# A change to a kernel

A Trainium2 kernel in raw Bass. Each change is traced through the code before it is run; then its result is given, and at the end why.

## The inputs

From the reference program:

~~~python
kernel_name = 'mk_dlrm_tower_d1_rec_r8_d1d704'
~~~

The reference program's inputs, by name, type and shape:

~~~text
dense_ctx: float32 [1024, 16]
ids: int32 [1024, 39]
tbl_0: float32 [1250, 16]
tbl_1: float32 [12500, 16]
tbl_2: float32 [1250, 16]
tbl_3: float32 [12500, 16]
tbl_4: float32 [12500, 16]
tbl_5: float32 [12500, 16]
tbl_6: float32 [125000, 16]
tbl_7: float32 [1000, 16]
tbl_8: float32 [1250, 16]
tbl_9: float32 [12500, 16]
tbl_10: float32 [1000, 16]
tbl_11: float32 [1000, 16]
tbl_12: float32 [125000, 16]
tbl_13: float32 [1250, 16]
tbl_14: float32 [12500, 16]
tbl_15: float32 [125000, 16]
tbl_16: float32 [12500, 16]
tbl_17: float32 [1250, 16]
tbl_18: float32 [12500, 16]
tbl_19: float32 [1000, 16]
tbl_20: float32 [12500, 16]
tbl_21: float32 [1250, 16]
tbl_22: float32 [125000, 16]
tbl_23: float32 [1000, 16]
tbl_24: float32 [1250, 16]
tbl_25: float32 [125000, 16]
tbl_26: float32 [1250, 16]
tbl_27: float32 [12500, 16]
tbl_28: float32 [12500, 16]
tbl_29: float32 [125000, 16]
tbl_30: float32 [12500, 16]
tbl_31: float32 [12500, 16]
tbl_32: float32 [12500, 16]
tbl_33: float32 [1000, 16]
tbl_34: float32 [1250, 16]
tbl_35: float32 [1000, 16]
tbl_36: float32 [1250, 16]
tbl_37: float32 [1250, 16]
tbl_38: float32 [12500, 16]
W_top1: float32 [272, 512]
b_top1: float32 [512]
W_top2: float32 [512, 256]
b_top2: float32 [256]
W_top3: float32 [256, 1]
L0_rec_W1: float32 [128, 39, 39]
L0_rec_b1: float32 [128]
L0_rec_W2: float32 [128, 128, 39]
L0_rec_b2: float32 [128]
~~~

## The kernel

This version passes the check below. Parts that the changes do not touch are left out, as marked.

~~~python
import itertools
from contextlib import ExitStack
import numpy as np
import concourse.bass as bass
from concourse import mybir
from concourse.alu_op_type import AluOpType as ALU
ACT = mybir.ActivationFunctionType
F32 = mybir.dt.float32
F32R = mybir.dt.float32r
I32 = mybir.dt.int32
P = 128
B, M, D = 1024, 39, 16
S = 128
CTX = 16
F1, F2 = 512, 256
BT = 32
Q = P // BT
DT = D // Q
N = DT * P
TILES = B // BT
PAIRS = 2 * TILES
LOOKUPS = -(-M // Q)
LOOKED = 8
SOON = 4
SHIFTS = (M + 1) // 2
ZP = 15
K1 = P
C1 = -(-(SHIFTS * M - ZP) // K1)
SPLIT = (0, 1, 2, 3, 4, 5)
ZH, ZW, ZL = 2 * M, 96, 112
ONE_H, ONE_L = ZH + ZP, ZW + ZP
MB = 4
MA = 12
MD = M - MA
D_BANKS = -(-MD // MB)
A_BANKS = -(-MA // MB)
D_LAST = 5
ORDER = "DDADDADDAD"
EARLY = 1
LATE = 4
SLOTS = len(ORDER)
TILE_SLOTS = 2 * SLOTS
RING = 3
assert ORDER.count("D") == D_BANKS and ORDER.count("A") == A_BANKS
BK_ACC1, BK_T = 6, 7
STT_PER_PAIR = 2 * MD + 2
ACT_PER_PAIR = 2 * MA
ADDS_PER_PAIR = A_BANKS + 3
LAST_ADDS = 4
LOOKUPS_FIRST, LOOKUPS_NEXT = 3 * LOOKUPS, 5
FIRST_TILES = 2
GROUPS = ((0, 512), (512, 960), (960, 1024))
def fields(kind, j):
    if kind == "D":
        return range(MB * j, min(MB * j + MB, MD))
    if kind == "L":
        return range(MB * (D_LAST + j), min(MB * (D_LAST + j) + MB, MD))
    return range(MD + MB * j, min(MD + MB * j + MB, M))
def d_banks(p):
    return D_LAST if p == PAIRS - 1 else D_BANKS
# ... lines 61 to 76 left out
BANK_SLOTS = bank_order()
BANKS = [bank for banks in BANK_SLOTS for bank in banks]
NTH = {bank: n for n, bank in enumerate(BANKS)}
LAST_BANKS = [2 * (n % RING) + sub for n in range(len(BANKS) - 3, len(BANKS)) for sub in range(2)]
TAIL_1, TAIL_2, TAIL_3 = (BK_ACC1, *LAST_BANKS[0:3]), LAST_BANKS[3:5], LAST_BANKS[5]
def stt_count(p, j):
    return p * STT_PER_PAIR + 2 * sum(len(fields("D", k)) for k in range(j + 1)) + 2 * (j == d_banks(p) - 1)
def act_count(p, j):
    return p * ACT_PER_PAIR + 2 * sum(len(fields("A", k)) for k in range(j + 1))
def last_count(j):
    return PAIRS * ACT_PER_PAIR + 2 * sum(len(fields("L", k)) for k in range(j + 1))
def layer1_steps(p, s):
    slot = SLOTS * p + s
    if 2 * slot <= C1:
        return [(1, v) for v in (2 * slot, 2 * slot + 1) if v <= C1]
    for t in range(2, TILES):
        at = TILE_SLOTS * (t - 2)
        first, apart = (15, 1) if t == 2 else (at + 11, 2) if t < SOON else (at + 6, 3)
        v, rest = divmod(slot - first, apart)
        if rest == 0 and 0 <= v <= C1:
            return [(t, v)]
    return []
def is_split(t, v):
    return t >= SOON and v in SPLIT
def splits(t, v):
    return sum(is_split(u, w) for u in range(t + 1) for w in range(C1) if (u, w) <= (t, v))
def split_after(p, j):
    slots = [s for s, kind in enumerate(ORDER) if kind == "D"] + [SLOTS]
    return [at for s in range(slots[j], slots[j + 1]) for at in layer1_steps(p, s) if is_split(*at)]
PUT_DVE, PUT_ACT = (0, 1), (2, 3)
def split_pair(t):
    return 2 * t - 4 if t < SOON else 2 * t - 5
SPLIT_IN = {split_pair(t): t for t in range(2, TILES)}
def turn_step(p, s):
    t = SPLIT_IN.get(p - 1)
    return t if t is not None and s == (3 if t == 2 else 0 if t < SOON else 4) else None
def lookups(p):
    return 7 if p < 6 else 6
def high_slots(p):
    return (6, 7) if p == 0 else (0, 1) if SPLIT_IN[p] < SOON else (3, 6)
def sums_step(p, s):
    return p // 2 - 1 if p % 2 == 0 and p and s == 5 else None
MLP_AT = {}
for g, tile, at in ((0, 17, (0, 8, 11, 14, 20, 28, 34)), (1, 30, (8, 11, 14, 17, 20, 23, 27))):
    for s, step in zip(at, [(1, c) for c in range(F1 // P)] + [(2, c) for c in range(F2 // P)] + [(3, 0)]):
        MLP_AT[TILE_SLOTS * tile + s] = (g, *step)
def mlp_step(p, s):
    return MLP_AT.get(SLOTS * p + s)
# ... lines 125 to 137 left out
STAGED = staging_uses()
STAGING = list(STAGED)
MLP_STEPS = [use[1:] for use in STAGING if use[0] == "mlp"]
def cin_tower(nc, table, ids_first, ids, first_row, w1a, w1b, fold, w2, b2, sel, ident, rows_sum, wt1, wt1c, bt1, wt2, bt2, wt3, ctx_t, out):
    with ExitStack() as stack:
        def sb(name, shape, dt=F32):
            return stack.enter_context(nc.sbuf_tensor(name, shape, dt))
        def sem(name):
            return stack.enter_context(nc.semaphore(name))
        ps = stack.enter_context(nc.psum_tensor("ps", [P, 8, N], F32))
        ids_sb = sb("ids_sb", [P, TILES, LOOKUPS], I32)
        first_row_sb = sb("first_row_sb", [P, LOOKUPS], I32)
        rows = sb("rows", [P, TILES, LOOKUPS], I32)
        looked = sb("looked", [P, LOOKED, LOOKUPS, D])
        e = sb("e", [P, TILES, M, DT])
        prod = sb("prod", [P, LOOKED, ZP * DT])
        e_hl = sb("e_hl", [P, LOOKED, P, DT])
        x0t = sb("x0t", [P, 2, N], F32R)
        sel_st = sb("sel_st", [2 * M, C1, K1])
        sel_r = sb("sel_r", [2 * M, C1, K1], F32R)
        ident_sb = sb("ident_sb", [P, P])
        rows_sum_sb = sb("rows_sum_sb", [P, BT])
        w1_sb = sb("w1_sb", [K1, C1 + 1, S])
# ... lines 161 to 181 left out
        xu = sb("xu", [S, 2 * BT])
        p1 = sb("p1", [S, B])
        p2t = sb("p2t", [S, B])
        bt1_sb = sb("bt1_sb", [P, F1 // P])
        bt2_sb = sb("bt2_sb", [P, F2 // P])
        wt1_sb = sb("wt1_sb", [P, 2, F1])
        wt1c_sb = sb("wt1c_sb", [CTX, F1])
        wt2_sb = sb("wt2_sb", [P, F1 // P, F2])
        wt3_sb = sb("wt3_sb", [P, F2 // P])
        ctx_sb = sb("ctx_sb", [CTX, B])
        hid1 = w2_st[:, 0:F1 // P * N].rearrange("p (c n) -> p c n", n=N)
        hid2 = w2_st[:, F1 // P * N:(F1 + F2) // P * N].rearrange("p (c n) -> p c n", n=N)
        y_sb = w2_st[0:1, (F1 + F2) // P * N:(F1 + F2) // P * N + B]
        s_ids = sem("s_ids")
        s_ids_all = sem("s_ids_all")
        s_sel = sem("s_sel")
        s_w1 = sem("s_w1")
        s_w2a = sem("s_w2a")
        s_w2d = sem("s_w2d")
        s_const = sem("s_const")
        s_mlpw = sem("s_mlpw")
        s_rows = sem("s_rows")
        s_look = [sem(f"s_look{t}") for t in range(TILES)]
        s_put = [sem(f"s_put{t}") for t in range(FIRST_TILES, TILES)]
        s_put_act = sem("s_put_act")
        s_put_dve = sem("s_put_dve")
        s_eh = sem("s_eh")
        s_el = sem("s_el")
        s_el_first = sem("s_el_first")
# ... lines 211 to 216 left out
        s_full = sem("s_full")
# ... lines 218 to 236 left out
        s_fy = sem("s_fy")
        s_fsum = sem("s_fsum")
# ... lines 239 to 245 left out
        mlp_weights = ((wt1_sb[:], wt1), (wt1c_sb[:], wt1c), (wt2_sb[:], wt2), (wt3_sb[:], wt3), (bt1_sb[:], bt1),
                       (bt2_sb[:], bt2), (ctx_sb[:], ctx_t))
        def emb(p, sub, m):
            return e[:, p // 2, m, 2 * (p % 2) + sub:2 * (p % 2) + sub + 1]
        def put_in_place(t, k, q):
            return (e[q * BT:(q + 1) * BT, t, k:M:Q, :],
                    looked[k * BT:(k + 1) * BT, t % LOOKED, 0:len(range(k, M, Q)), q * DT:(q + 1) * DT])
        def wait_put(engine, t):
            if t < FIRST_TILES:
                engine.wait_ge(s_put_act, Q * len(PUT_ACT) * (t + 1))
                engine.wait_ge(s_put_dve, Q * len(PUT_DVE) * (t + 1))
            else:
                engine.wait_ge(s_put[t - FIRST_TILES], 16 * Q * Q)
        def multiplied_out(engine, t):
            wait_put(engine, t)
            if t >= LOOKED:
                engine.wait_ge(s_eh, 3 * (t - LOOKED + 1))
            x = [e[:, t, m:m + ZP, :].rearrange("p m d -> p (m d)") for m in (0, SHIFTS - 1)]
            engine.tensor_tensor(prod[:, t % LOOKED, :], *x, ALU.mult).then_inc(s_prod_first if t < FIRST_TILES else s_prod, 1)
        def low_parts(engine, t):
            done, hl = s_el_first if t < FIRST_TILES else s_el, e_hl[:, t % LOOKED, :, :].rearrange("p m d -> p (m d)")
            engine.wait_ge(s_eh, 3 * t + 1)
            engine.tensor_tensor(hl[:, M * DT:2 * M * DT], e[:, t, :, :].rearrange("p m d -> p (m d)"), hl[:, 0:M * DT],
                                 ALU.subtract).then_inc(done, 1)
            engine.wait_ge(s_eh, 3 * t + 2)
            engine.tensor_tensor(hl[:, ZL * DT:(ZL + ZP) * DT], prod[:, t % LOOKED, :], hl[:, ZH * DT:(ZH + ZP) * DT],
                                 ALU.subtract).then_inc(done, 1)
        def y_bank(n, sub, width):
            return ps[:, 2 * (n % RING) + sub, 0:width]
        def drained(n):
            kind, p, j = BANKS[n]
            if kind == "L":
                return s_fy, last_count(j)
            return (s_stt, stt_count(p, j)) if kind == "D" else (s_fy, act_count(p, j))
        P1_OPS = 4
        with nc.Block() as block:
            @block.sync
            def _(sp):
                sp.dma_start(ids_sb[:, 0:FIRST_TILES, :], ids_first).then_inc(s_ids, 16)
                sp.dma_start(first_row_sb[:], first_row).then_inc(s_ids, 16)
                for dst, src in ((w1_sb[:], w1a), (w1b_sb[:], w1b), (fold_sb[:], fold)):
                    sp.dma_start(dst, src).then_inc(s_w1, 16)
                sp.dma_start(sel_st[:], sel).then_inc(s_sel, 16)
                sp.dma_start(ids_sb[:, FIRST_TILES:TILES, :], ids).then_inc(s_ids_all, 16)
                for dst, src in constants:
                    sp.dma_start(dst, src).then_inc(s_const, 16)
                sp.dma_start(w2_st[:, MD * S:], w2[:, MD * S:]).then_inc(s_w2a, 16)
                sp.dma_start(w2_st[:, 0:MD * S], w2[:, 0:MD * S]).then_inc(s_w2d, 16)
                sp.wait_ge(s_look[0], 16 * LOOKUPS)
                for dst, src in mlp_weights:
                    sp.dma_start(dst, src).then_inc(s_mlpw, 16)
                for t in range(FIRST_TILES, TILES):
                    sp.wait_ge(s_look[t], 16 * LOOKUPS)
                    for k in range(Q):
                        for q in range(Q):
                            sp.dma_start(*put_in_place(t, k, q)).then_inc(s_put[t - FIRST_TILES], 16)
                sp.wait_ge(s_tail, 7)
                sp.dma_start(out, y_sb).then_inc(s_out, 16)
                sp.wait_ge(s_out, 16)
            @block.gpsimd
            def _(pool):
                def look_up(n):
                    t, j = divmod(n, LOOKUPS)
                    if j == 0 and t >= LOOKED:
                        wait_put(pool, t - LOOKED)
                    nc.gpsimd.indirect_dma_start(
                        looked[:, t % LOOKED, j, :], None, table, bass.IndirectOffsetOnAxis(rows[:, t, j:j + 1], 0)
                    ).then_inc(s_look[t], 16)
                def added(p, k, j, out, a, b):
                    pool.wait_ge(s_fy, act_count(p, j))
                    if k:
                        pool.wait_ge(s_fsum, ADDS_PER_PAIR * p + k)
                    nc.gpsimd.tensor_tensor(out, a, b, ALU.add).then_inc(s_fsum, 1)
                def first_fields(p):
                    f = fy[:, p % 2, :, 0, :]
                    added(p, 0, 0, f, f, b2_sb[:].rearrange("p (o s) -> p o s", o=1).to_broadcast([P, 2, S]))
                def middle_fields(p):
                    added(p, 1, 1, fy[:, p % 2, :, 0:4, :], fy[:, p % 2, :, 0:4, :], fy[:, p % 2, :, 4:8, :])
                def four_to_two(p, k, j, m):
                    added(p, k, j, fy[:, p % 2, :, m:m + 2, :], fy[:, p % 2, :, m:m + 2, :], fy[:, p % 2, :, m + 2:m + 4, :])
                def last_two(p):
                    added(p, 4, 2, fy[:, p % 2, :, 0:2, :], fy[:, p % 2, :, 0:2, :], fy[:, p % 2, :, 8:10, :])
                def whole_sum(p):
                    if p >= LATE + 2:
                        pool.wait_ge(s_stt, stt_count(p - 2, 0))
                    elif p >= 2:
                        pool.wait_ge(s_late, 2 * (p - 1))
                    added(p, 5, 2, fsum[:, p % 2, :, :], fy[:, p % 2, :, 0, :], fy[:, p % 2, :, 1, :])
                def last_sum():
                    p, h, n = PAIRS - 1, (PAIRS - 2) % 2, ADDS_PER_PAIR * PAIRS
                    pool.wait_ge(s_fy, last_count(0))
                    pool.wait_ge(s_fsum, n)
                    nc.gpsimd.tensor_tensor(fy[:, h, :, 0:2, :], fy[:, h, :, 0:2, :], fy[:, h, :, 2:4, :], ALU.add).then_inc(s_fsum, 1)
                    pool.wait_ge(s_fy, last_count(1))
                    pool.wait_ge(s_fsum, n + 1)
                    nc.gpsimd.tensor_tensor(fy[:, h, :, 0:2, :], fy[:, h, :, 0:2, :], fy[:, h, :, 4:6, :], ALU.add).then_inc(s_fsum, 1)
                    pool.wait_ge(s_fsum, n + 2)
                    nc.gpsimd.tensor_tensor(fy[:, h, :, 0, :], fy[:, h, :, 0, :], fy[:, h, :, 6, :], ALU.add).then_inc(s_fsum, 1)
                    pool.wait_ge(s_stt, stt_count(p - 1, 0))
                    pool.wait_ge(s_fsum, n + 3)
                    nc.gpsimd.tensor_tensor(fsum[:, h, :, :], fy[:, h, :, 0, :], fy[:, h, :, 1, :], ALU.add).then_inc(s_fsum, 1)
                def position_sum(t):
                    pool.wait_ge(s_x1, t + 1)
                    src, n = x1[:, t % 2, :], P1_OPS * t
                    for half, dst in ((2 * P, xs[:]), (P, xt[:]), (2 * BT, xu[:]), (BT, p1[:, t * BT:(t + 1) * BT])):
                        if n:
                            pool.wait_ge(s_p1, n)
                        nc.gpsimd.tensor_tensor(dst, src[:, 0:half], src[:, half:2 * half], ALU.add).then_inc(s_p1, 1)
                        src, n = dst, n + 1
                pool.wait_ge(s_rows, 1)
                for n in range(FIRST_TILES * LOOKUPS):
                    look_up(n)
                pool.wait_ge(s_rows, 2)
                for n in range(FIRST_TILES * LOOKUPS, LOOKUPS_FIRST):
                    look_up(n)
                pool.wait_ge(s_const, 16 * len(constants))
                first_fields(0)
                middle_fields(0)
# ... lines 364 to 372 left out
                for p in range(PAIRS):
# ... lines 374 to 377 left out
                    def look_ahead(count):
                        for k in itertools.islice(ahead, count):
                            look_up(k)
                    if mine_soon:
                        multiplied_out(nc.gpsimd, mine)
                    look_ahead(1)
                    if mine is not None and not mine_soon:
                        multiplied_out(nc.gpsimd, mine)
                    if then < PAIRS:
                        middle_fields(then)
                    look_ahead(1)
                    if mine_soon:
                        low_parts(nc.gpsimd, mine)
                    if then < PAIRS:
                        four_to_two(then, 2, 1, 0)
                    look_ahead(1)
                    if then < PAIRS:
                        four_to_two(then, 3, 2, 8)
# ... lines 396 to 403 left out
                    look_ahead(1)
                    if mine is not None and not mine_soon:
                        low_parts(nc.gpsimd, mine)
                    if p + 2 < PAIRS:
                        first_fields(p + 2)
                    look_ahead(lookups(p))
                last_sum()
            @block.scalar
            def _(act):
                def scaled_fields(p, j):
                    nth = NTH["A", p, j]
                    if j == 0 and p >= 2:
                        act.wait_ge(s_fsum, ADDS_PER_PAIR * (p - 1))
                    act.wait_ge(s_y, nth + 1)
                    for k, m in enumerate(fields("A", j)):
                        for sub in range(2):
                            nc.scalar.activation(fy[:, p % 2, sub, m - MD, :], ps[:, 2 * (nth % RING) + sub, k * S:(k + 1) * S],
                                                 ACT.Copy, scale=emb(p, sub, m)).then_inc(s_fy, 1)
                def last_scaled_fields(j):
                    p = PAIRS - 1
                    nth = NTH["L", p, j]
                    act.wait_ge(s_fsum, ADDS_PER_PAIR * p)
                    act.wait_ge(s_y, nth + 1)
                    for k, m in enumerate(fields("L", j)):
                        for sub in range(2):
                            nc.scalar.activation(fy[:, (p - 1) % 2, sub, m - MB * D_LAST, :],
                                                 ps[:, 2 * (nth % RING) + sub, k * S:(k + 1) * S],
                                                 ACT.Copy, scale=emb(p, sub, m)).then_inc(s_fy, 1)
                def turned(t):
                    act.wait_ge(s_full, STAGED["turn", t] + 1)
                    if t >= 2:
                        act.wait_ge(s_mm1, C1 * (t - 1))
                    nc.scalar.activation(x0t[:, t % 2, :], ps[:, BK_T, :], ACT.Copy).then_inc(s_x0t, 1)
                def square(t, v):
                    k = C1 * t + v
                    if t == 0:
                        act.wait_ge(s_rep0, v + 1)
                        src = ps[:, v, :]
                    else:
                        act.wait_ge(s_full, STAGED["expand", t, v] + 1)
                        src = ps[:, BK_T, :]
                    if k >= 2:
                        act.wait_ge(s_mm1, k - 1)
                    if is_split(t, v):
                        nc.scalar.activation(zh[:, k % 2, :], src, ACT.Square).then_inc(s_z1, 1)
                        nc.scalar.activation(src, src, ACT.Square).then_inc(s_sq, 1)
                    else:
                        nc.scalar.activation(z1[:, k % 2, :], src, ACT.Square).then_inc(s_z1, 1)
                def first_layer(t):
                    act.wait_ge(s_mm1, C1 * (t + 1))
                    if t >= 2:
                        act.wait_ge(s_y, NTH["D", 2 * (t - 2) + 1, D_BANKS - 1] + 1)
                    nc.scalar.activation(x1h[:, t % 2, :], ps[:, BK_ACC1, :], ACT.Relu).then_inc(s_x1h, 1)
                    if t >= 2:
                        act.wait_ge(s_p1, P1_OPS * (t - 1))
                    nc.scalar.activation(x1[:, t % 2, :], ps[:, BK_ACC1, :], ACT.Relu, scale=0.5).then_inc(s_x1, 1)
                def put(t):
                    act.wait_ge(s_look[t], 16 * LOOKUPS)
                    for k in PUT_ACT:
                        for q in range(Q):
                            nc.scalar.activation(*put_in_place(t, k, q), ACT.Copy).then_inc(s_put_act, 1)
                def high_part(t):
                    wait_put(act, t)
                    if t >= LOOKED:
                        act.wait_ge(s_full, STAGED["turn", t - LOOKED] + 1)
                    nc.scalar.activation(e_hl[:, t % LOOKED, 0:M, :].bitcast(F32R), e[:, t, :, :], ACT.Copy).then_inc(s_eh, 1)
                def products_high(t):
                    if t == 0:
                        act.wait_ge(s_ones, 1)
                    if t < FIRST_TILES:
                        act.wait_ge(s_prod_first, t + 1)
                    else:
                        act.wait_ge(s_prod, t - FIRST_TILES + 1)
                    src = prod[:, t % LOOKED, :].rearrange("p (m d) -> p m d", d=DT)
                    for row in (ZH, ZW):
                        nc.scalar.activation(e_hl[:, t % LOOKED, row:row + ZP, :].bitcast(F32R), src, ACT.Copy).then_inc(s_eh, 1)
                def sums_turned(t):
                    act.wait_ge(s_full, STAGED["sums", t] + 1)
                    nc.scalar.activation(p2t[:, t * BT:(t + 1) * BT], ps[:, BK_T, 0:BT], ACT.Copy).then_inc(s_p2t, 1)
                def mlp(g, layer, c):
                    lo, hi = GROUPS[g]
                    n = hi - lo
                    act.wait_ge(s_full, STAGED["mlp", g, layer, c] + 1)
                    if layer == 1:
                        nc.scalar.activation(hid1[:, c, 0:n], ps[:, BK_T, 0:n], ACT.Relu,
                                             bias=bt1_sb[:, c:c + 1]).then_inc(s_hid, 1)
                    elif layer == 2:
                        nc.scalar.activation(hid2[:, c, 0:n], ps[:, BK_T, 0:n], ACT.Relu,
                                             bias=bt2_sb[:, c:c + 1]).then_inc(s_hid, 1)
                    else:
                        nc.scalar.activation(y_sb[:, lo:hi], ps[0:1, BK_T, 0:n], ACT.Copy).then_inc(s_hid, 1)
                act.wait_ge(s_sel, 16)
                nc.scalar.activation(sel_r[:], sel_st[:], ACT.Copy).then_inc(s_selr, 1)
                act.wait_ge(s_fold, 1)
                nc.scalar.activation(w1_sb[0:M, 0, :], ps[0:M, BK_ACC1, 0:S], ACT.Copy).then_inc(s_w1ok, 1)
                nc.scalar.activation(wz[:], w1_sb[:, C1, :], ACT.Copy, scale=2.0).then_inc(s_wzh, 1)
                act.wait_ge(s_w2a, 16)
                nc.scalar.activation(w2h[:, MD * S:], w2_st[:, MD * S:], ACT.Copy, scale=0.5).then_inc(s_w2h, 1)
                act.wait_ge(s_w1ok, 1)
                nc.scalar.activation(w1h[:], w1_sb[:, 0:C1, :], ACT.Copy).then_inc(s_w1h, 1)
                put(0)
                high_part(0)
# ... lines 506 to 519 left out
                for p in range(PAIRS):
                    mine = SPLIT_IN.get(p)
                    for s in range(SLOTS):
# ... lines 523 to 532 left out
                            mlp(*step)
                        for kind, q, j in BANK_SLOTS[1 + SLOTS * p + s]:
                            if kind == "A":
                                scaled_fields(q, j)
                            elif kind == "L":
                                last_scaled_fields(j)
                        if mine is not None and s == high_slots(p)[0]:
                            high_part(mine)
                        if mine is not None and s == high_slots(p)[1]:
                            products_high(mine)
                sums_turned(TILES - 1)
                lo, hi = GROUPS[2]
                n = hi - lo
                for c in range(F1 // P):
                    act.wait_ge(s_tail_mm, c + 1)
                    nc.scalar.activation(hid1[:, c, 0:n], ps[:, TAIL_1[c], 0:n], ACT.Relu, bias=bt1_sb[:, c:c + 1]).then_inc(s_tail, 1)
                for c in range(F2 // P):
                    act.wait_ge(s_tail_mm, F1 // P + c + 1)
                    nc.scalar.activation(hid2[:, c, 0:n], ps[:, TAIL_2[c], 0:n], ACT.Relu,
                                         bias=bt2_sb[:, c:c + 1]).then_inc(s_tail, 1)
                act.wait_ge(s_tail_mm, F1 // P + F2 // P + 1)
                nc.scalar.activation(y_sb[:, lo:hi], ps[0:1, TAIL_3, 0:n], ACT.Copy).then_inc(s_tail, 1)
            @block.vector
            def _(dve):
                def put(t):
                    dve.wait_ge(s_look[t], 16 * LOOKUPS)
                    for k in PUT_DVE:
                        for q in range(Q):
                            nc.vector.tensor_copy(*put_in_place(t, k, q)).then_inc(s_put_dve, 1)
                def w2_low(cols):
                    nc.vector.scalar_tensor_tensor(w2l[:, cols], w2_st[:, cols], 0.5, w2h[:, cols], ALU.mult,
                                                   ALU.subtract).then_inc(s_w2l, 1)
                def square_low(t, v):
                    k = C1 * t + v
                    dve.wait_ge(s_sq, splits(t, v))
                    if k >= 2:
                        dve.wait_ge(s_mm1, k - 1)
                    nc.vector.tensor_tensor(zl[:, k % 2, :], ps[:, BK_T, :], zh[:, k % 2, :], ALU.subtract).then_inc(s_zl, 1)
                def first_layer_low(t):
                    dve.wait_ge(s_x1, t + 1)
                    nc.vector.scalar_tensor_tensor(x1l[:, t % 2, :], ps[:, BK_ACC1, :], 0.0, x1h[:, t % 2, :], ALU.max,
                                                   ALU.subtract).then_inc(s_x1l, 1)
                dve.wait_ge(s_ids, 2 * 16)
                row = first_row_sb[:].rearrange("p (o x) -> p o x", o=1)
                nc.vector.tensor_tensor(rows[:, 0:FIRST_TILES, :], ids_sb[:, 0:FIRST_TILES, :],
                                        row.to_broadcast([P, FIRST_TILES, LOOKUPS]), ALU.add).then_inc(s_rows, 1)
                nc.vector.memset(e_hl[:, :, ZH:P, :], 1.0).then_inc(s_ones, 1)
                dve.wait_ge(s_w1, 3 * 16)
                nc.vector.tensor_tensor(w1_sb[:], w1_sb[:], w1b_sb[:], ALU.add).then_inc(s_w1sum, 1)
                dve.wait_ge(s_ids_all, 16)
                nc.vector.tensor_tensor(rows[:, FIRST_TILES:TILES, :], ids_sb[:, FIRST_TILES:TILES, :],
                                        row.to_broadcast([P, TILES - FIRST_TILES, LOOKUPS]), ALU.add).then_inc(s_rows, 1)
                dve.wait_ge(s_wzh, 1)
                nc.vector.scalar_tensor_tensor(wz[ZW:ZL, :], w1_sb[ZW:ZL, C1, :], 2.0, wz[ZW:ZL, :], ALU.mult,
                                               ALU.subtract).then_inc(s_wz, 1)
                put(0)
                multiplied_out(nc.vector, 0)
                low_parts(nc.vector, 0)
                dve.wait_ge(s_w2h, 1)
                w2_low(slice(MD * S, M * S))
                dve.wait_ge(s_w2d, 16)
                nc.vector.tensor_scalar(w2h[:, 0:MD * S], w2_st[:, 0:MD * S], 0.5, None, ALU.mult).then_inc(s_w2h, 1)
                dve.wait_ge(s_w2h, 2)
                w2_low(slice(0, MD * S))
                dve.wait_ge(s_w1h, 1)
                nc.vector.tensor_tensor(w1l[:], w1_sb[:, 0:C1, :], w1h[:], ALU.subtract).then_inc(s_w1l, 1)
                first_layer_low(0)
                put(1)
                multiplied_out(nc.vector, 1)
                low_parts(nc.vector, 1)
                for p in range(PAIRS):
                    n = p * STT_PER_PAIR
                    last = d_banks(p) - 1
                    for j in range(last + 1):
                        nth = NTH["D", p, j]
                        dve.wait_ge(s_y, nth + 1)
                        for k, m in enumerate(fields("D", j)):
                            for sub in range(2):
                                if m == 0 and p >= LATE:
                                    dve.wait_ge(s_fsum, ADDS_PER_PAIR * (p + 1))
                                if n >= 2:
                                    dve.wait_ge(s_stt, n - 1)
                                y = ps[:, 2 * (nth % RING) + sub, k * S:(k + 1) * S]
                                if m == 0 and p < LATE:
                                    nc.vector.tensor_scalar(acc[:, sub, :], y, emb(p, sub, m), None, ALU.mult).then_inc(s_stt, 1)
                                    n += 1
                                    continue
                                nc.vector.scalar_tensor_tensor(
                                    acc[:, sub, :] if m < fields("D", last)[-1] else y, y, emb(p, sub, m),
                                    acc[:, sub, :] if m else fsum[:, p % 2, sub, :], ALU.mult, ALU.add).then_inc(s_stt, 1)
                                n += 1
                        if p % 2 == 0 and j == (3 if p else 5) and p // 2 + 1 < TILES:
                            first_layer_low(p // 2 + 1)
                        for at in split_after(p, j):
                            square_low(*at)
                    for sub in range(2):
                        x2 = ps[:, 2 * (nth % RING) + sub, k * S:(k + 1) * S]
                        if p < LATE:
                            dve.wait_ge(s_fsum, ADDS_PER_PAIR * (p + 1))
                            dve.wait_ge(s_stt, stt_count(p, last) - 3 + sub)
                            nc.vector.scalar_tensor_tensor(x2, x2, 0.0, fsum[:, p % 2, sub, :], ALU.add, ALU.add).then_inc(s_late, 1)
                            dve.wait_ge(s_late, 2 * p + sub + 1)
                        elif p == PAIRS - 1:
                            dve.wait_ge(s_fsum, ADDS_PER_PAIR * PAIRS + LAST_ADDS)
                            dve.wait_ge(s_stt, stt_count(p, last) - 3 + sub)
                            nc.vector.scalar_tensor_tensor(x2, x2, 0.0, fsum[:, (p - 1) % 2, sub, :], ALU.add, ALU.add).then_inc(s_late, 1)
                            dve.wait_ge(s_late, 2 * LATE + sub + 1)
                        mine = p2[:, p // 2 % 2, :]
                        dve.wait_ge(s_stt, n - 1 + sub)
                        if p % 2 or sub:
                            nc.vector.scalar_tensor_tensor(mine, x2, 0.0, mine, ALU.max, ALU.add).then_inc(s_stt, 1)
                        else:
                            if p >= 4:
                                dve.wait_ge(s_full, STAGED["sums", p // 2 - 2] + 1)
                            nc.vector.tensor_scalar(mine, x2, 0.0, None, ALU.max).then_inc(s_stt, 1)
                        n += 1
            @block.tensor
            def _(pe):
                def staging(use):
                    if STAGED[use]:
                        kind, *at = STAGING[STAGED[use] - 1]
                        if kind == "turn":
                            pe.wait_ge(s_x0t, at[0] + 1)
                        elif kind == "expand":
                            if is_split(*at):
                                pe.wait_ge(s_zl, splits(*at))
                            else:
                                pe.wait_ge(s_z1, C1 * at[0] + at[1] + 1)
                        elif kind == "sums":
                            pe.wait_ge(s_p2t, at[0] + 1)
                        else:
                            pe.wait_ge(s_hid, MLP_STEPS.index(tuple(at)) + 1)
                def turn(t):
                    pe.wait_ge(s_eh, 3 * t + 3)
                    if t < FIRST_TILES:
                        pe.wait_ge(s_el_first, 2 * t + 2)
                    else:
                        pe.wait_ge(s_el, 2 * (t - FIRST_TILES) + 2)
                    staging(("turn", t))
                    for d in range(DT):
                        mm = nc.tensor.transpose(ps[:, BK_T, d * P:(d + 1) * P],
                                                 e_hl[:, t % LOOKED, :, d], ident_sb[:])
                    mm.then_inc(s_full, 1)
                def expand(t, v):
                    if v == 0:
                        pe.wait_ge(s_x0t, t + 1)
                    if t == 0:
                        nc.tensor.matmul(ps[:, v, :], sel_r[:, v, :], x0t[0:2 * M, t % 2, :], start=True,
                                         stop=True).then_inc(s_rep0, 1)
                    else:
                        staging(("expand", t, v))
                        nc.tensor.matmul(ps[:, BK_T, :], sel_r[:, v, :], x0t[0:2 * M, t % 2, :], start=True,
                                         stop=True).then_inc(s_full, 1)
                def layer1_products(t):
                    if t:
                        pe.wait_ge(s_x1l, t)
                    nc.tensor.matmul(ps[:, BK_ACC1, :], wz[:], x0t[:, t % 2, :], start=True, stop=False)
                def layer1(t, v):
                    k = C1 * t + v
                    pe.wait_ge(s_z1, k + 1)
                    if is_split(t, v):
                        nc.tensor.matmul(ps[:, BK_ACC1, :], w1h[:, v, :], zh[:, k % 2, :], start=False, stop=False)
                        nc.tensor.matmul(ps[:, BK_ACC1, :], w1l[:, v, :], zh[:, k % 2, :], start=False, stop=False)
                        pe.wait_ge(s_zl, splits(t, v))
                        mm = nc.tensor.matmul(ps[:, BK_ACC1, :], w1h[:, v, :], zl[:, k % 2, :], start=False, stop=(v == C1 - 1))
                    else:
                        mm = nc.tensor.matmul(ps[:, BK_ACC1, :], w1_sb[:, v, :], z1[:, k % 2, :], start=False,
                                              stop=(v == C1 - 1))
                    mm.then_inc(s_mm1, 1)
                def layer1_at(t, v):
                    if v < C1:
                        expand(t, v)
                    if v:
                        layer1(t, v - 1)
                    else:
                        layer1_products(t)
# ... lines 709 to 728 left out
                def sums(t):
                    pe.wait_ge(s_stt, stt_count(2 * t + 1, d_banks(2 * t + 1) - 1))
                    staging(("sums", t))
                    mm = nc.tensor.matmul(ps[:, BK_T, 0:BT], p2[:, t % 2, :], rows_sum_sb[:], start=True, stop=True)
                    mm.then_inc(s_full, 1)
                def mlp(g, layer, c):
                    lo, hi = GROUPS[g]
                    f, y = slice(c * P, (c + 1) * P), ps[:, BK_T, 0:hi - lo]
                    if layer == 1:
                        if c == 0:
                            pe.wait_ge(s_mlpw, 16 * len(mlp_weights))
                            pe.wait_ge(s_p2t, hi // BT)
                            pe.wait_ge(s_p1, P1_OPS * hi // BT)
                        terms = [(wt1_sb[:, 0, f], p1[:, lo:hi]), (wt1_sb[:, 1, f], p2t[:, lo:hi]),
                                 (wt1c_sb[:, f], ctx_sb[:, lo:hi])]
                    elif layer == 2:
                        pe.wait_ge(s_hid, 7 * g + 4)
                        terms = [(wt2_sb[:, k, f], hid1[:, k, 0:hi - lo]) for k in range(F1 // P)]
                    else:
                        pe.wait_ge(s_hid, 7 * g + 6)
                        y = ps[0:1, BK_T, 0:hi - lo]
                        terms = [(wt3_sb[:, k:k + 1], hid2[:, k, 0:hi - lo]) for k in range(F2 // P)]
                    staging(("mlp", g, layer, c))
                    for k, (w, x) in enumerate(terms):
                        mm = nc.tensor.matmul(y, w, x, start=(k == 0), stop=(k == len(terms) - 1))
                    mm.then_inc(s_full, 1)
                pe.wait_ge(s_const, 16 * len(constants))
                pe.wait_ge(s_w1sum, 1)
                for v in range(C1):
# ... lines 758 to 772 left out
                for p in range(PAIRS):
                    for s in range(SLOTS):
# ... lines 775 to 782 left out
                        if step := mlp_step(p, s):
                            mlp(*step)
                lo, hi = GROUPS[2]
                n = hi - lo
                pe.wait_ge(s_p1, P1_OPS * TILES)
                pe.wait_ge(s_mlpw, 16 * len(mlp_weights))
                for c in range(F1 // P):
                    f = slice(c * P, (c + 1) * P)
                    if c == 1:
                        pe.wait_ge(*drained(len(BANKS) - 3))
                    elif c == 3:
                        pe.wait_ge(*drained(len(BANKS) - 2))
                    nc.tensor.matmul(ps[:, TAIL_1[c], 0:n], wt1_sb[:, 0, f], p1[:, lo:hi], start=True, stop=False)
                    nc.tensor.matmul(ps[:, TAIL_1[c], 0:n], wt1c_sb[:, f], ctx_sb[:, lo:hi], start=False, stop=False)
                sums(TILES - 1)
                pe.wait_ge(s_p2t, TILES)
                for c in range(F1 // P):
                    f = slice(c * P, (c + 1) * P)
                    nc.tensor.matmul(ps[:, TAIL_1[c], 0:n], wt1_sb[:, 1, f], p2t[:, lo:hi], start=False, stop=True).then_inc(s_tail_mm, 1)
                for c in range(F2 // P):
                    f = slice(c * P, (c + 1) * P)
# ... lines 804 to 808 left out
                for k in range(F2 // P):
                    pe.wait_ge(s_tail, F1 // P + k + 1)
                    mm = nc.tensor.matmul(ps[0:1, TAIL_3, 0:n], wt3_sb[:, k:k + 1], hid2[:, k, 0:n], start=(k == 0),
                                          stop=(k == F2 // P - 1))
                mm.then_inc(s_tail_mm, 1)
def pair_rows():
    n = np.arange(C1 * K1).reshape(C1, K1)
    n = n + ZP * (n >= (SHIFTS - 1) * M)
    shift, h = n // M, n % M
    return h, (h + shift) % M, shift, shift < SHIFTS
def selection():
    sel = np.zeros((2 * M, C1, K1), np.float32)
    h, m, _, there = pair_rows()
    for p in range(K1):
        for k in range(C1):
            if there[k, p]:
                sel[[h[k, p], m[k, p]], k, p] = 1
    sel[M:] = sel[:M]
    return sel
def kernel(**inputs):
# ... lines 829 to 837 left out
    for row in (ZH, ZW, ZL):
# ... lines 839 to 842 left out
    for row in (h, m):
        fold[pp, kk, row[kk, pp]] = np.where(shift[kk, pp] > 0, -1, 1)
    tables = [x[f"tbl_{f}"] for f in range(M)]
    ids = np.zeros((TILES, BT, LOOKUPS * Q), np.int32)
    ids[:, :, 0:M] = x["ids"].reshape(TILES, BT, M)
    ids = ids.reshape(TILES, BT, LOOKUPS, Q).transpose(3, 1, 0, 2).reshape(P, TILES, LOOKUPS)
    first_row = np.zeros(LOOKUPS * Q, np.int32)
    first_row[1:M] = list(itertools.accumulate(t.shape[0] for t in tables))[:-1]
    first_row = np.repeat(first_row.reshape(LOOKUPS, Q).T, BT, axis=0)
    arrays = {
        "ids_first": ids[:, 0:FIRST_TILES], "ids": ids[:, FIRST_TILES:], "first_row": first_row,
        "w1a": w1a, "w1b": w1b, "fold": fold,
        "w2": x["L0_rec_W2"].transpose(1, 2, 0).reshape(S, M * S),
        "b2": np.broadcast_to(x["L0_rec_b2"], (P, S)),
        "sel": selection(), "ident": np.eye(P, dtype=np.float32), "rows_sum": np.tile(np.eye(BT, dtype=np.float32), (Q, 1)),
        "wt1": x["W_top1"][:2 * S].reshape(2, S, F1).transpose(1, 0, 2), "wt1c": x["W_top1"][2 * S:],
        "bt1": x["b_top1"].reshape(F1 // P, P).T,
        "wt2": x["W_top2"].reshape(F1 // P, P, F2).transpose(1, 0, 2),
        "bt2": x["b_top2"].reshape(F2 // P, P).T,
        "wt3": x["W_top3"].reshape(F2 // P, P).T,
        "ctx_t": x["dense_ctx"].T,
    }
    nc = bacc.Bacc("TRN2", target_bir_lowering=False, num_devices=1)
    data, aps = {}, {}
    for name, a in {**arrays, "table": np.concatenate(tables)}.items():
        data[f"in_{name}"] = np.ascontiguousarray(a)
        aps[name] = nc.dram_tensor(f"in_{name}", a.shape, mybir.dt.from_np(a.dtype), kind="ExternalInput").ap()
    out = nc.dram_tensor("out_y", (B, 1), F32, kind="ExternalOutput").ap()
# ... lines 871 to 874 left out
~~~

## The check

Each version is built for the chip and then run in the instruction-level simulator with its race detector on. The run must end, and the outputs must be finite and agree with the reference within bounds. A version can fail by a data race, a semaphore race, a deadlock, NaN or inf, wrong values, a read of memory that it has not written, or a refusal by the build. The simulator fills memory that was never written with NaN and refuses most reads of bytes that still belong to an earlier tile.

## Change 1, to the kernel above

~~~diff
--- before.py
+++ after.py
@@ -12,6 +12,8 @@
 B, M, D = 1024, 39, 16
 S = 128
 CTX = 16
+CTX_ROWS = (0, 32, 64)
+CTX_K = CTX_ROWS[-1] + CTX
 F1, F2 = 512, 256
 BT = 32
 Q = P // BT
@@ -21,7 +23,8 @@
 PAIRS = 2 * TILES
 LOOKUPS = -(-M // Q)
 LOOKED = 8
-SOON = 4
+HELD = 4
+SOON = 6
 SHIFTS = (M + 1) // 2
 ZP = 15
 K1 = P
@@ -37,7 +40,7 @@
 D_LAST = 5
 ORDER = "DDADDADDAD"
 EARLY = 1
-LATE = 4
+LATE = 7
 SLOTS = len(ORDER)
 TILE_SLOTS = 2 * SLOTS
 RING = 3
@@ -111,9 +114,10 @@
     t = SPLIT_IN.get(p - 1)
     return t if t is not None and s == (3 if t == 2 else 0 if t < SOON else 4) else None
 def lookups(p):
-    return 7 if p < 6 else 6
+    return 6 if p == 0 or p >= 4 else 5
 def high_slots(p):
-    return (6, 7) if p == 0 else (0, 1) if SPLIT_IN[p] < SOON else (3, 6)
+    return (6, 7) if p == 0 else (4, 5) if p == 2 else (1, 4) if SPLIT_IN[p] < SOON else (3, 6)
+CONTEXT_AT, CONTEXT_LOW = (14, 9), (16, 18)
 def sums_step(p, s):
     return p // 2 - 1 if p % 2 == 0 and p and s == 5 else None
 MLP_AT = {}
@@ -151,7 +155,7 @@
         looked = sb("looked", [P, LOOKED, LOOKUPS, D])
         e = sb("e", [P, TILES, M, DT])
         prod = sb("prod", [P, LOOKED, ZP * DT])
-        e_hl = sb("e_hl", [P, LOOKED, P, DT])
+        e_hl = sb("e_hl", [P, HELD, P, DT])
         x0t = sb("x0t", [P, 2, N], F32R)
         sel_st = sb("sel_st", [2 * M, C1, K1])
         sel_r = sb("sel_r", [2 * M, C1, K1], F32R)
@@ -185,10 +189,12 @@
         bt1_sb = sb("bt1_sb", [P, F1 // P])
         bt2_sb = sb("bt2_sb", [P, F2 // P])
         wt1_sb = sb("wt1_sb", [P, 2, F1])
-        wt1c_sb = sb("wt1c_sb", [CTX, F1])
+        wt1c_sb = sb("wt1c_sb", [CTX_K, F1])
+        wt1c_r = sb("wt1c_r", [CTX_K, F1], F32R)
         wt2_sb = sb("wt2_sb", [P, F1 // P, F2])
         wt3_sb = sb("wt3_sb", [P, F2 // P])
-        ctx_sb = sb("ctx_sb", [CTX, B])
+        ctx_sb = sb("ctx_sb", [CTX_K, B])
+        ctx_r = sb("ctx_r", [CTX_K, B], F32R)
         hid1 = w2_st[:, 0:F1 // P * N].rearrange("p (c n) -> p c n", n=N)
         hid2 = w2_st[:, F1 // P * N:(F1 + F2) // P * N].rearrange("p (c n) -> p c n", n=N)
         y_sb = w2_st[0:1, (F1 + F2) // P * N:(F1 + F2) // P * N + B]
@@ -200,6 +206,8 @@
         s_w2d = sem("s_w2d")
         s_const = sem("s_const")
         s_mlpw = sem("s_mlpw")
+        s_ctxh = sem("s_ctxh")
+        s_ctxl = sem("s_ctxl")
         s_rows = sem("s_rows")
         s_look = [sem(f"s_look{t}") for t in range(TILES)]
         s_put = [sem(f"s_put{t}") for t in range(FIRST_TILES, TILES)]
@@ -263,7 +271,7 @@
             x = [e[:, t, m:m + ZP, :].rearrange("p m d -> p (m d)") for m in (0, SHIFTS - 1)]
             engine.tensor_tensor(prod[:, t % LOOKED, :], *x, ALU.mult).then_inc(s_prod_first if t < FIRST_TILES else s_prod, 1)
         def low_parts(engine, t):
-            done, hl = s_el_first if t < FIRST_TILES else s_el, e_hl[:, t % LOOKED, :, :].rearrange("p m d -> p (m d)")
+            done, hl = s_el_first if t < FIRST_TILES else s_el, e_hl[:, t % HELD, :, :].rearrange("p m d -> p (m d)")
             engine.wait_ge(s_eh, 3 * t + 1)
             engine.tensor_tensor(hl[:, M * DT:2 * M * DT], e[:, t, :, :].rearrange("p m d -> p (m d)"), hl[:, 0:M * DT],
                                  ALU.subtract).then_inc(done, 1)
@@ -344,6 +352,14 @@
                     pool.wait_ge(s_stt, stt_count(p - 1, 0))
                     pool.wait_ge(s_fsum, n + 3)
                     nc.gpsimd.tensor_tensor(fsum[:, h, :, :], fy[:, h, :, 0, :], fy[:, h, :, 1, :], ALU.add).then_inc(s_fsum, 1)
+                def context_low():
+                    rows = slice(CTX_ROWS[1], CTX_ROWS[1] + CTX)
+                    pool.wait_ge(s_ctxh, 1)
+                    nc.gpsimd.tensor_tensor(ctx_r[rows, :], ctx_sb[rows, :], ctx_r[rows, :], ALU.subtract).then_inc(s_ctxl, 1)
+                def context_weights_low():
+                    rows = slice(CTX_ROWS[2], CTX_ROWS[2] + CTX)
+                    pool.wait_ge(s_ctxh, 2)
+                    nc.gpsimd.tensor_tensor(wt1c_r[rows, :], wt1c_sb[rows, :], wt1c_r[rows, :], ALU.subtract).then_inc(s_ctxl, 1)
                 def position_sum(t):
                     pool.wait_ge(s_x1, t + 1)
                     src, n = x1[:, t % 2, :], P1_OPS * t
@@ -383,10 +399,12 @@
                     look_ahead(1)
                     if mine is not None and not mine_soon:
                         multiplied_out(nc.gpsimd, mine)
+                    if p == 2:
+                        low_parts(nc.gpsimd, mine)
                     if then < PAIRS:
                         middle_fields(then)
                     look_ahead(1)
-                    if mine_soon:
+                    if mine_soon and p != 2:
                         low_parts(nc.gpsimd, mine)
                     if then < PAIRS:
                         four_to_two(then, 2, 1, 0)
@@ -407,6 +425,10 @@
                     if p + 2 < PAIRS:
                         first_fields(p + 2)
                     look_ahead(lookups(p))
+                    if p == CONTEXT_LOW[0]:
+                        context_low()
+                    elif p == CONTEXT_LOW[1]:
+                        context_weights_low()
                 last_sum()
             @block.scalar
             def _(act):
@@ -464,9 +486,9 @@
                             nc.scalar.activation(*put_in_place(t, k, q), ACT.Copy).then_inc(s_put_act, 1)
                 def high_part(t):
                     wait_put(act, t)
-                    if t >= LOOKED:
-                        act.wait_ge(s_full, STAGED["turn", t - LOOKED] + 1)
-                    nc.scalar.activation(e_hl[:, t % LOOKED, 0:M, :].bitcast(F32R), e[:, t, :, :], ACT.Copy).then_inc(s_eh, 1)
+                    if t >= HELD:
+                        act.wait_ge(s_full, STAGED["turn", t - HELD] + 1)
+                    nc.scalar.activation(e_hl[:, t % HELD, 0:M, :].bitcast(F32R), e[:, t, :, :], ACT.Copy).then_inc(s_eh, 1)
                 def products_high(t):
                     if t == 0:
                         act.wait_ge(s_ones, 1)
@@ -476,7 +498,11 @@
                         act.wait_ge(s_prod, t - FIRST_TILES + 1)
                     src = prod[:, t % LOOKED, :].rearrange("p (m d) -> p m d", d=DT)
                     for row in (ZH, ZW):
-                        nc.scalar.activation(e_hl[:, t % LOOKED, row:row + ZP, :].bitcast(F32R), src, ACT.Copy).then_inc(s_eh, 1)
+                        nc.scalar.activation(e_hl[:, t % HELD, row:row + ZP, :].bitcast(F32R), src, ACT.Copy).then_inc(s_eh, 1)
+                def context_high():
+                    act.wait_ge(s_mlpw, 16 * len(mlp_weights))
+                    nc.scalar.activation(ctx_r[:], ctx_sb[:], ACT.Copy).then_inc(s_ctxh, 1)
+                    nc.scalar.activation(wt1c_r[:], wt1c_sb[:], ACT.Copy).then_inc(s_ctxh, 1)
                 def sums_turned(t):
                     act.wait_ge(s_full, STAGED["sums", t] + 1)
                     nc.scalar.activation(p2t[:, t * BT:(t + 1) * BT], ps[:, BK_T, 0:BT], ACT.Copy).then_inc(s_p2t, 1)
@@ -536,6 +562,8 @@
                                 scaled_fields(q, j)
                             elif kind == "L":
                                 last_scaled_fields(j)
+                        if (p, s) == CONTEXT_AT:
+                            context_high()
                         if mine is not None and s == high_slots(p)[0]:
                             high_part(mine)
                         if mine is not None and s == high_slots(p)[1]:
@@ -671,7 +699,7 @@
                     staging(("turn", t))
                     for d in range(DT):
                         mm = nc.tensor.transpose(ps[:, BK_T, d * P:(d + 1) * P],
-                                                 e_hl[:, t % LOOKED, :, d], ident_sb[:])
+                                                 e_hl[:, t % HELD, :, d], ident_sb[:])
                     mm.then_inc(s_full, 1)
                 def expand(t, v):
                     if v == 0:
@@ -737,10 +765,11 @@
                     if layer == 1:
                         if c == 0:
                             pe.wait_ge(s_mlpw, 16 * len(mlp_weights))
+                            pe.wait_ge(s_ctxl, 2)
                             pe.wait_ge(s_p2t, hi // BT)
                             pe.wait_ge(s_p1, P1_OPS * hi // BT)
                         terms = [(wt1_sb[:, 0, f], p1[:, lo:hi]), (wt1_sb[:, 1, f], p2t[:, lo:hi]),
-                                 (wt1c_sb[:, f], ctx_sb[:, lo:hi])]
+                                 (wt1c_r[:, f], ctx_r[:, lo:hi])]
                     elif layer == 2:
                         pe.wait_ge(s_hid, 7 * g + 4)
                         terms = [(wt2_sb[:, k, f], hid1[:, k, 0:hi - lo]) for k in range(F1 // P)]
@@ -786,6 +815,7 @@
                 n = hi - lo
                 pe.wait_ge(s_p1, P1_OPS * TILES)
                 pe.wait_ge(s_mlpw, 16 * len(mlp_weights))
+                pe.wait_ge(s_ctxl, 2)
                 for c in range(F1 // P):
                     f = slice(c * P, (c + 1) * P)
                     if c == 1:
@@ -793,7 +823,7 @@
                     elif c == 3:
                         pe.wait_ge(*drained(len(BANKS) - 2))
                     nc.tensor.matmul(ps[:, TAIL_1[c], 0:n], wt1_sb[:, 0, f], p1[:, lo:hi], start=True, stop=False)
-                    nc.tensor.matmul(ps[:, TAIL_1[c], 0:n], wt1c_sb[:, f], ctx_sb[:, lo:hi], start=False, stop=False)
+                    nc.tensor.matmul(ps[:, TAIL_1[c], 0:n], wt1c_r[:, f], ctx_r[:, lo:hi], start=False, stop=False)
                 sums(TILES - 1)
                 pe.wait_ge(s_p2t, TILES)
                 for c in range(F1 // P):
@@ -849,18 +879,21 @@
     first_row = np.zeros(LOOKUPS * Q, np.int32)
     first_row[1:M] = list(itertools.accumulate(t.shape[0] for t in tables))[:-1]
     first_row = np.repeat(first_row.reshape(LOOKUPS, Q).T, BT, axis=0)
+    wt1c, ctx_t = np.zeros((CTX_K, F1), np.float32), np.zeros((CTX_K, B), np.float32)
+    for row in CTX_ROWS:
+        wt1c[row:row + CTX], ctx_t[row:row + CTX] = x["W_top1"][2 * S:], x["dense_ctx"].T
     arrays = {
         "ids_first": ids[:, 0:FIRST_TILES], "ids": ids[:, FIRST_TILES:], "first_row": first_row,
         "w1a": w1a, "w1b": w1b, "fold": fold,
         "w2": x["L0_rec_W2"].transpose(1, 2, 0).reshape(S, M * S),
         "b2": np.broadcast_to(x["L0_rec_b2"], (P, S)),
         "sel": selection(), "ident": np.eye(P, dtype=np.float32), "rows_sum": np.tile(np.eye(BT, dtype=np.float32), (Q, 1)),
-        "wt1": x["W_top1"][:2 * S].reshape(2, S, F1).transpose(1, 0, 2), "wt1c": x["W_top1"][2 * S:],
+        "wt1": x["W_top1"][:2 * S].reshape(2, S, F1).transpose(1, 0, 2), "wt1c": wt1c,
         "bt1": x["b_top1"].reshape(F1 // P, P).T,
         "wt2": x["W_top2"].reshape(F1 // P, P, F2).transpose(1, 0, 2),
         "bt2": x["b_top2"].reshape(F2 // P, P).T,
         "wt3": x["W_top3"].reshape(F2 // P, P).T,
-        "ctx_t": x["dense_ctx"].T,
+        "ctx_t": ctx_t,
     }
     nc = bacc.Bacc("TRN2", target_bir_lowering=False, num_devices=1)
     data, aps = {}, {}
~~~

### Trace

1. The diff, hunk by hunk.
- `CTX_ROWS = (0, 32, 64)`, `CTX_K = 80`.
- `HELD = 4`, `SOON` 4 to 6, `LATE` 4 to 7: moves `layer1_steps`, `is_split`, `split_pair`, `turn_step`, `s_late` counts.
- `lookups`, `high_slots` retimed; `CONTEXT_AT = (14, 9)`, `CONTEXT_LOW = (16, 18)`.
- `e_hl` shrinks to 4 slots in `low_parts`, `high_part`, `products_high`, `turn`.
- `wt1c_sb`, `ctx_sb` grow to 80 partitions; new F32R `wt1c_r`, `ctx_r`; semaphores `s_ctxh`, `s_ctxl`.
- GpSimd: `context_low`, `context_weights_low`; `low_parts` moved up at p == 2.
- ScalarE: `context_high`. TensorE: wait `s_ctxl >= 2`, operands `wt1c_r`, `ctx_r`.
- Host: three copies of the context arrays, zeros between.

2. Space per partition. `e_hl` falls from 8·128·4·4 = 16384 to 8192 bytes. `wt1c_r` adds 2048 and `ctx_r` 4096. More partitions cost no further bytes per partition. Net change is −2048 bytes.

3. Context values. After `context_high`, all 80 rows of both `_r` tensors hold high parts. Rows 32..47 of `ctx_r` become ctx − high; rows 64..79 of `wt1c_r` become w − high. The contraction gives wh·ch + wh·cl + wl·ch, and rows 16..31 and 48..63 are zeros loaded from the host. That is the full product up to wl·cl.

4. Context ordering. DMA → `act.wait_ge(s_mlpw, 16 * len(mlp_weights))` → copies → `pool.wait_ge(s_ctxh, 1)` / `(s_ctxh, 2)` → `pe.wait_ge(s_ctxl, 2)`. Both waits on `s_ctxh` count one engine's increments. `s_ctxl >= 2` is the full count and covers both ScalarE copies through GpSimd's waits. The first use is slot 20·17 = 340, pair 34, later than pair 18, so no cycle forms.

5. Context operands. Each GpSimd subtract has both SBUF inputs and the output on one partition range, starting at 32 or 64, 16 partitions, none in PSUM. `context_low` reads `ctx_sb` (F32) and `ctx_r` (F32R) and writes F32R, so the matmul operands are written only under the F32R name. The DMA destinations stay F32, so no cast rides on the SP queue. The matmuls have K = 80 from partition 0, M = 128, n = 512, 448, 64, all even and within a bank. Whether GpSimd may write F32R, and whether F32 and F32R matmuls may share a group, the Trainium skill does not say; no verdict rests on it.

6. Split schedule. `split_pair`: t = 2,3,4,5 → 0,2,4,6; t = 6,7,8 → 7,9,11; t = 31 → 57. Turns: tile 2 at slot 13, tiles 3,4,5 at slots 30, 50, 70, tile 6 at pair 8 slot 4 = 84, tile 7 at 104. C1 = ceil(765/128) = 6. Layer steps: tile 2 slots 15..21, tile 3 31..43, tile 4 51..63, tile 5 71..83, tile 6 86..104, tile 7 from 106. The ranges are disjoint. Tile 5's last step (83) precedes turn 6 (84), and `turned(6)` waits `s_mm1 >= 30`, tile 4's end. Tiles 4 and 5 now take the unsplit path, consistently on three engines through `is_split`.

7. Is an `e_hl` slot overwritten before its transposes finish? `high_part(t)` waits `s_full >= STAGED["turn", t-4] + 1`, attached to the last transpose; the Trainium skill page "PSUM — Partial Sum Buffer" states that matmuls complete in program order. Tile 4 (pair 4) waits on turn 0; tile 6 (pair 7) on turn 2 at slot 13; tile 31 (pair 57) on turn 27 at pair 50. All lie in the past. `products_high(t)` issues after that wait on ScalarE. `low_parts(t)` waits `s_eh >= 3t+1`, which follows it. Turn t−4 itself waited for `s_el` (`s_el_first` for tiles 0 and 1), so the earlier reads of the slot are covered. The memset `e_hl[:, :, ZH:P, :]` covers all four slots. `prod` keeps `% LOOKED` and its wait.

8. `s_eh` order. `high_slots` gives (6,7), (4,5), then (1,4) at p = 4, 6, and (3,6): always high part first, so counts 3t+1..3t+3 keep their meaning. At p = 7, `SPLIT_IN[7] = 6` is not below `SOON`: (3,6).

9. Does the moved `low_parts` at p = 2 close a cycle? GpSimd runs `multiplied_out(3)`, then waits `s_eh >= 10` and `>= 11`, from ScalarE slots (2,4) and (2,5), before `middle_fields(then)`. ScalarE must pass any `scaled_fields(q, 0)` before those slots, waiting `s_fsum >= 6(q-1)`. Before the loop only `first_fields(0)` and `middle_fields(0)` are printed, and iteration p ends with `first_fields(p + 2)`. Since `s_fsum` counts adds in order, pairs 0..p+1 are fully added when iteration p ends. Entering p = 2, `s_fsum` = 19, enough for q ≤ 4. At the end of iteration 1, `first_fields(3)` needs the first A bank of pair 3, so ScalarE must scale that bank before slot (2,4): A banks must run more than a pair ahead. The same demand held before, more tightly, with `high_slots(2) = (0, 1)` feeding `low_parts` in iteration 2 after `first_fields(3)`: there ScalarE ran ahead to pair 3's bank without needing GpSimd's iteration 2. Correction: it needs only `s_fsum >= 12` and TensorE progress. `then`, `bank_order` and `layer2` are left out; the bank's slot cannot be fixed.

10. For p = 4, 6: `middle_fields(then)` needs A bank 1 of pair `then`, and precedes `low_parts`; `products_high` at slot 4 needs only `multiplied_out`, first in the iteration. Turn at slot 0 of pair p+1 needs `low_parts`. Before the change p = 2 had this same order, and `then` is untouched, so A bank 1 of `then` precedes that turn, given the uniform `ORDER`.

11. Lookups. Total 320, first 30. `look_ahead(1)` is printed four times per pair, plus `lookups(p)`: at least 10, 9, 9, 9, then 10 per pair. Cumulative at iteration start: p=2: 49, p=4: 67, p=6: 87, p=7: 97. `multiplied_out(t)` needs 10(t+1): tile 3 40, tile 4 50, tile 5 60, tile 6 70, tile 31 320 (exhausted near p = 30). From tile 10 on, `look_up` waits on the put of t−8, which SP issues after earlier lookups only; tiles 8 and 9 wait on puts that ScalarE and VectorE make before their pair loops. No shortfall.

12. `LATE = 7`. VectorE raises `s_late` twice for p = 0..6, total 14; the last pair waits 15, 16. `whole_sum(p)` for p = 2..8 waits `2(p-1)`, at most 14, the read of `fsum` by pair p−2. From p = 9 it waits `stt_count(p-2, 0)`, where pair 7 reads `fsum` at m == 0. `s_stt` counts per pair are equal on both paths. The late path defers the `s_fsum` wait, which loosens VectorE.

13. Weighing. No printed line yields a race, miscount or wrong value. The riskiest reuse is the four-slot `e_hl`, closed by `act.wait_ge(s_full, STAGED["turn", t - HELD] + 1)`; the riskiest new access is TensorE's read of `ctx_r`, closed by `pe.wait_ge(s_ctxl, 2)`. Remaining doubt lies in a build refusal of the F32R operands and in cycles through unprinted slot order. The forecast is a pass.

Verdict before the run: it passes the check (chance of passing: 66 in 100).

### Result

The version failed with a data race.

~~~text
RaceCondition: Serialization hazard (Pool instruction with Q7 core 2 reading SBUF partitions 32-47 then Pool instruction with Q7 core 0 reading SBUF partitions 32-47): the earlier instruction is Pool instruction #315 and engine Pool is only synchronized with Pool instructions through #312 when the current instruction issues; two Q7 cores both reading, or both writing, the same 16 SBUF partitions at the same time can corrupt data and hang the Pool engine (seen on trn2 hardware). Make the Pool engine wait for the earlier instruction's completion before it issues the current one.
Earlier instruction:
I-1469 :  PL TensorTensor wait:S[s_fy]>=440 out=[dt.float32@fy_set:[[6144, 128], [1536, 2], [1, 128]]] in=[dt.float32@fy_set:[[6144, 128], [1536, 2], [1, 128]], dt.float32@b2_sb_set:[[128, 128], [0, 2], [1, 128]]] op=AluOpType.add  update:S[s_fsum]++1
Current instruction:
I-1471 :  PL TensorTensor wait:S[s_ctxh]>=1 out=[dt.float32r@ctx_r_set+32768:[[1024, 16], [1, 1024]]] in=[dt.float32@ctx_sb_set+32768:[[1024, 16], [1, 1024]], dt.float32r@ctx_r_set+32768:[[1024, 16], [1, 1024]]] op=AluOpType.subtract  update:S[s_ctxl]++1
~~~

## Trying a fix

The message pairs `first_fields(18)`, whose `s_fy` wait is 18·24 + 8 = 440, with `context_low()` at p = 16. Q7 cores count from an operand's start partition: partitions 32-47 belong to core 2 in the full-height add, to core 0 in the subtract starting at 32. `s_ctxh >= 1` orders ScalarE's copy, not #315, so #315 may still run. `CONTEXT_LOW` and the two 16-partition subtracts set this off. `context_weights_low()` has the same slip at 64-79, core 4 against core 0, after `first_fields(20)`; the full-height Pool instructions after either subtract have it in reverse. Pool must wait for `first_fields(p + 2)`, count 6(p + 2) + 1 = 109 and 121, and then for each subtract's own `s_ctxl`. The call site serves both and knows p.

~~~diff
--- before.py
+++ after.py
@@ -426,8 +426,12 @@
                         first_fields(p + 2)
                     look_ahead(lookups(p))
+                    if p in CONTEXT_LOW:
+                        pool.wait_ge(s_fsum, ADDS_PER_PAIR * (p + 2) + 1)
                     if p == CONTEXT_LOW[0]:
                         context_low()
+                        pool.wait_ge(s_ctxl, 1)
                     elif p == CONTEXT_LOW[1]:
                         context_weights_low()
+                        pool.wait_ge(s_ctxl, 2)
                 last_sum()
             @block.scalar
~~~

The waits put both subtracts after every earlier Pool add and before every later one, so neither core mapping overlaps the other. Each wait counts increments that Pool has already issued, so it closes no cycle; the counts 109 and 121 rest on the left-out lines likely finishing pair p + 1 before `first_fields(p + 2)`. No space is added. A later fault that the first hid, in values or in the retimed schedule, is the larger risk. Chance of passing: 86 in 100.

The patched version failed with a data race.

~~~text
RaceCondition: Serialization hazard (Pool instruction with Q7 core 2 reading SBUF partitions 32-47 then Pool instruction with Q7 core 0 reading SBUF partitions 32-47): the earlier instruction completes at semaphore $122 >= 160 and engine Pool has only waited for $122 >= 0 when the current instruction issues; two Q7 cores both reading, or both writing, the same 16 SBUF partitions at the same time can corrupt data and hang the Pool engine (seen on trn2 hardware). Make the Pool engine wait for the earlier instruction's completion before it issues the current one.
Earlier instruction:
[cut]
~~~

### A second try, on top of the first

The first cause and waits held for the adds, but the patch fell short: it never covered the lookups. The new message names cores 2 and 0 on 32-47 again, with the earlier instruction cut. Completion at 160 on a semaphore fits `s_look[t]`, 16 · `LOOKUPS` = 160; that instruction is likely an `indirect_dma_start` reading `rows[:, t, j:j + 1]` at full height. `first_fields(p + 2)` is followed by `look_ahead(lookups(p))`, and Pool never waits for `s_look`. Waiting on `s_look` for the lookups in flight would need the number issued, which rests on left-out lines, and would repeat at 64-79. Both subtracts therefore belong off Pool. VectorE has no Q7 cores and already makes such subtracts into low parts. Pool's two waits go with them; `s_ctxh` and `s_ctxl` keep their counts.

~~~diff
--- before.py
+++ after.py
@@ -353,12 +353,4 @@
                     pool.wait_ge(s_fsum, n + 3)
                     nc.gpsimd.tensor_tensor(fsum[:, h, :, :], fy[:, h, :, 0, :], fy[:, h, :, 1, :], ALU.add).then_inc(s_fsum, 1)
-                def context_low():
-                    rows = slice(CTX_ROWS[1], CTX_ROWS[1] + CTX)
-                    pool.wait_ge(s_ctxh, 1)
-                    nc.gpsimd.tensor_tensor(ctx_r[rows, :], ctx_sb[rows, :], ctx_r[rows, :], ALU.subtract).then_inc(s_ctxl, 1)
-                def context_weights_low():
-                    rows = slice(CTX_ROWS[2], CTX_ROWS[2] + CTX)
-                    pool.wait_ge(s_ctxh, 2)
-                    nc.gpsimd.tensor_tensor(wt1c_r[rows, :], wt1c_sb[rows, :], wt1c_r[rows, :], ALU.subtract).then_inc(s_ctxl, 1)
                 def position_sum(t):
                     pool.wait_ge(s_x1, t + 1)
@@ -426,12 +418,4 @@
                         first_fields(p + 2)
                     look_ahead(lookups(p))
-                    if p in CONTEXT_LOW:
-                        pool.wait_ge(s_fsum, ADDS_PER_PAIR * (p + 2) + 1)
-                    if p == CONTEXT_LOW[0]:
-                        context_low()
-                        pool.wait_ge(s_ctxl, 1)
-                    elif p == CONTEXT_LOW[1]:
-                        context_weights_low()
-                        pool.wait_ge(s_ctxl, 2)
                 last_sum()
             @block.scalar
@@ -605,4 +589,12 @@
                     nc.vector.scalar_tensor_tensor(x1l[:, t % 2, :], ps[:, BK_ACC1, :], 0.0, x1h[:, t % 2, :], ALU.max,
                                                    ALU.subtract).then_inc(s_x1l, 1)
+                def context_low():
+                    part = slice(CTX_ROWS[1], CTX_ROWS[1] + CTX)
+                    dve.wait_ge(s_ctxh, 1)
+                    nc.vector.tensor_tensor(ctx_r[part, :], ctx_sb[part, :], ctx_r[part, :], ALU.subtract).then_inc(s_ctxl, 1)
+                def context_weights_low():
+                    part = slice(CTX_ROWS[2], CTX_ROWS[2] + CTX)
+                    dve.wait_ge(s_ctxh, 2)
+                    nc.vector.tensor_tensor(wt1c_r[part, :], wt1c_sb[part, :], wt1c_r[part, :], ALU.subtract).then_inc(s_ctxl, 1)
                 dve.wait_ge(s_ids, 2 * 16)
                 row = first_row_sb[:].rearrange("p (o x) -> p o x", o=1)
@@ -679,4 +671,8 @@
                             nc.vector.tensor_scalar(mine, x2, 0.0, None, ALU.max).then_inc(s_stt, 1)
                         n += 1
+                    if p == CONTEXT_LOW[0]:
+                        context_low()
+                    elif p == CONTEXT_LOW[1]:
+                        context_weights_low()
             @block.tensor
             def _(pe):
~~~

Every Pool compute instruction printed then starts at partition 0, so each core stays on its own partitions. Both VectorE inputs start in one quadrant, and `s_ctxh` carries the order from the DMAs through ScalarE. VectorE waits after pair 16 for ScalarE's slot (14, 9), likely long past; TensorE first needs `s_ctxl` at pair 34, so a cycle is unlikely. Space and counts are unchanged. A fault hidden until now remains the main doubt. Chance of passing: 88 in 100.

The patched version passed the check.

The diff takes both partial-height subtracts off Pool, and the run reports no such hazard. The left-out GpSimd lines are not shown, so that every other Pool compute instruction starts at partition 0 rests on this run. The patched version was not run on a chip. The patch cures the fault and gives up GpSimd as the place of both subtracts, so VectorE now waits for `s_ctxh`. "Pool never waits for `s_look`" holds only for direct waits: `wait_put(pool, t - LOOKED)` covers older lookups through SP. No run tested the move of `context_weights_low` alone.

## Why change 1 failed

The deciding rule comes from the messages: two Q7 cores may not both read, or both write, the same 16 partitions at once, even in different tensors. The Trainium skill page "GPSIMD Engine Reference" agrees that consecutive Pool instructions are no barrier between cores. Before the change, the printed GpSimd `tensor_tensor` calls spanned partitions 0-127, so their core assignment never shifted. The first message reports corruption and hangs on trn2.

The second run adds that the wait must also cover a neighbour that ends on a different semaphore. That instruction is cut from the message; its count of 160 suggests a lookup on `s_look`, so the neighbour need not be a compute instruction.

The trace in hindsight. Step 5 stood on the fault: "Each GpSimd subtract has both SBUF inputs and the output on one partition range, starting at 32 or 64, 16 partitions, none in PSUM." It tested legality and did not ask which cores serve a partial range. Step 4 ordered the subtracts against ScalarE and TensorE alone.

No step asked whether the subtracts' GpSimd neighbours could still be running. They include the add in `first_fields(p + 2)`, printed just above the call, and the lookups of `look_ahead`. Step 13 is therefore false where it says "No printed line yields a race", and the riskiest new access was the subtract in `context_low`, not TensorE's read of `ctx_r`.

Step 11 is doubtful. It added `lookups(p)` on top of four single lookups, yet only one id lies between I-1469 and I-1471. `lookups(p)` is likely the total per pair, giving, with `LOOKUPS_NEXT` more before the loop, 46, 56, 68, 74 at p = 2, 4, 6, 7. That still meets tile 6's 70, and it leaves lookups still to be issued at p = 16, as the second run suggests. The definition of `ahead` is left out.

To carry over. When a change adds a GpSimd compute instruction whose operands start at another partition than those of its GpSimd neighbours, work out which core serves each 16 partitions in both. Where a different core reads, or a different core writes, the same 16 partitions in an instruction that may still be in flight, check for a wait on that instruction's completion, likely indirect DMAs too, and for a wait on the new one before a later instruction that overlaps it in this way, even where they share no tensor. Waits on other engines' semaphores order the Q7 cores only where those counts themselves follow the earlier GpSimd instructions. Where such waits are hard to count, use an engine without Q7 cores.
